# A change to a kernel

A Trainium2 kernel in raw Bass. Each change is traced through the code before it is run; then its result is given, and at the end why.

## The inputs

From the reference program:

~~~python
kernel_name = 'mk_decoder_postln_d1_seqx_r4_3c1b0a'
~~~

The reference program's inputs, by name, type and shape:

~~~text
x: float32 [16, 256, 256]
ctx_1024: float32 [16, 256, 256]
L0_attn_Wq: float32 [256, 256]
L0_attn_bq: float32 [256]
L0_attn_Wk: float32 [256, 256]
L0_attn_bk: float32 [256]
L0_attn_Wv: float32 [256, 256]
L0_attn_bv: float32 [256]
L0_attn_Wo: float32 [256, 256]
L0_attn_bo: float32 [256]
L0_xattn_in_proj_w: float32 [768, 256]
L0_xattn_in_proj_b: float32 [768]
L0_xattn_out_proj_w: float32 [256, 256]
L0_xattn_out_proj_b: float32 [256]
L0_ffn_router_weight: float32 [32, 256]
L0_ffn_router_bias: float32 [32]
L0_ffn_gate_w: float32 [32, 128, 256]
L0_ffn_up_w: float32 [32, 128, 256]
L0_ffn_down_w: float32 [32, 256, 128]
L0_ffn_shared_gate_w: float32 [256, 256]
L0_ffn_shared_up_w: float32 [256, 256]
L0_ffn_shared_down_w: float32 [256, 256]
~~~

## The kernel

This version passes the check below. Parts that the changes do not touch are left out, as marked.

~~~python
import numpy as np
import concourse.bass as bass
from concourse import mybir
from contextlib import ExitStack
import functools
P = 128
D = 256
DK = D // P
S = 256
T = S // P
H, HD = 16, 16
CH = 64
NP = H // 2
E, EI = 32, 128
# ... lines 15 to 18 left out
LN_EPS = 1e-5
BIG = 1e30
RW = D + 2
UNROLL = 8
ROWS = 16
YS = 4
# ... lines 25 to 39 stand in the diff
    *(f"{n}{u}" for n in ("st_rowa", "st_rowb") for u in range(2)),
    *(f"ld_row{u}" for u in range(ROWS)), *(f"st_y{u}" for u in range(YS)))
def quarters(rows, full):
    tails = range(E + 1)
    most = 0
    for n4 in tails:
# ... lines 46 to 56 left out
def shapes(nseq):
    n = nseq * S
# ... lines 59 to 61 left out
def slots(nseq):
    _, _, full, groups = shapes(nseq)
# ... lines 64 to 68 left out
def constants(nseq):
    n, region, full, groups = shapes(nseq)
# ... lines 71 to 89 left out
    at, out = 0, {}
    for name, a in zip(("ident", "before", "ones", "headmask", "denmask", "spread", "region", "upto", "number",
                        "part", "part32", "minus", "round", "nowhere"), parts):
        out[name] = (at, a.shape[1])
        at += a.shape[1]
    return out, np.concatenate([a.astype(np.float32) for a in parts], axis=1)
def build(nc, d, out):
    F32, I32 = mybir.dt.float32, mybir.dt.int32
    ALU, ACT, AX = mybir.AluOpType, mybir.ActivationFunctionType, mybir.AxisListType
    nseq = d["x"].shape[0]
    N, REGION, FULL, GROUPS = shapes(nseq)
    CC, _ = constants(nseq)
    TABLE = CC["number"][1]
    SLOTS = slots(nseq)
    BLOCKS = len(SLOTS)
    TILES = N // P
    routed = nc.dram_tensor("routed", (E * REGION, RW), F32).ap()
    y = nc.dram_tensor("y", (TOPK * N + BLOCKS * P, D), F32).ap()
    inner = nc.dram_tensor("inner", (P, nseq * DK * S), F32).ap()
    ctx = ExitStack()
    with ctx:
# ... lines 111 to 117 left out
        def c(name, rows=P):
            at, w = CC[name]
            return const[0:rows, at:at + w]
# ... lines 121 to 149 left out
        zrow = sb("zrow", [P, RW])
# ... lines 151 to 155 left out
        SHARE = E // nseq * 3 * D
        LATE = 3072 // SHARE
        def late(at, n):
            return w_flat[:, (nseq - LATE) * SHARE + at:(nseq - LATE) * SHARE + at + n]
# ... lines 160 to 205 left out
        row = [sa(f"row{u}", [P, TOPK, T, RW]) for u in range(2)]
# ... lines 207 to 239 left out
        rowsb = [sb(f"rowsb{u}", [P, RW]) for u in range(ROWS)]
# ... lines 241 to 249 left out
        hs_sb = sb("hs_sb", [P, nseq, DK, S])
# ... lines 251 to 257 left out
        SEM = {name: sem(name) for name in SEMAPHORES}
        def after(e, semaphore, value):
            if value > 0:
                e.wait_ge(semaphore, value)
# ... lines 262 to 279 left out
        def live(i):
            return 0 <= i < nseq
        def transpose(e, o, i):
            return e.transpose(o, i, ident)
        def pe_setup(e):
            e.wait_ge(SEM["v_zrow"], 1)
            for _ in range(5):
                e.matmul(bank[7][:, 0:D], zrow[:, 0:P], zrow[:, 0:D], start=True, stop=True)
            e.wait_ge(SEM["ld_qk"], 16 * 2)
# ... lines 289 to 301 left out
            e.wait_ge(SEM["ld_vo"], 16)
# ... lines 303 to 307 left out
        def pe_setup_out(e):
            e.wait_ge(SEM["ld_const"], 16 * 5)
            for j, w in enumerate((wo, w_cross[:, :, 3, :])):
                for k in range(DK):
                    e.matmul(bank[2][:, j * D:(j + 1) * D], rep[:, k, 1 + j, :], w[:, k, :],
                             start=k == 0, stop=False)
                m = e.matmul(bank[2][:, j * D:(j + 1) * D], c("ones", 1), bo_rows[:, j, :], start=False, stop=True)
# ... lines 315 to 321 stand in the diff
                                 start=k == 0, stop=k == DK - 1)
            m.then_inc(SEM["p_z"], 1)
        def pe_vo(e, i):
            after(e, SEM["a_v"], i)
            after(e, SEM["v_ve2"], i - 2)
            for t in range(T):
# ... lines 328 to 343 left out
            m.then_inc(SEM["p_prT"], 1)
        def pe_av1(e, i):
            e.wait_ge(SEM["a_prT"], i + 1)
            for t in range(T):
                for u in range(T):
                    m = e.matmul(bank[2][:, t * D:(t + 1) * D], prT[i % 2][:, t, u, :], vo[:, u, :],
# ... lines 350 to 355 stand in the diff
            m.then_inc(SEM["p_x1T"], 1)
        def pe_k(e, i):
            for db in range(DK):
                for k in range(DK):
                    m = e.matmul(bank[1][:, db * S:(db + 1) * S], w_cross[:, k, 1, db * P:(db + 1) * P],
                                 cT[:, k, :, 0:2, :], start=k == 0, stop=k == DK - 1)
            m.then_inc(SEM["p_k"], 1)
        def pe_v(e, i):
            e.wait_ge(SEM["ld_cT"], 16 * (i + 1))
            after(e, SEM["a_vo"], min(i + 1, nseq))
# ... lines 366 to 379 left out
        def pe_scores2(e, i):
            e.wait_ge(SEM["a_q"], i + 1)
            after(e, SEM["v_ve1"], min(i + 2, nseq))
            for t in range(T):
                for hf in range(DK):
                    for a in range(2):
                        for j in range(4):
                            ch, rows = 2 * t + a, slice(32 * j, 32 * j + 32)
                            at = (t * DK + hf) * 2 * CH
                            m = e.matmul(bank[0 + j][a * CH:(a + 1) * CH, at:at + 2 * CH],
                                         qT[rows, hf, ch * CH:(ch + 1) * CH],
                                         kM[i % 2][rows, hf, ch, :, :], start=True, stop=True)
            m.then_inc(SEM["p_s2"], 1)
        def pe_pTa(e, i):
            e.wait_ge(SEM["a_sha"], i + 1)
            after(e, SEM["v_shb"], min(i + 1, nseq))
# ... lines 396 to 407 left out
        def pe_den(e, i):
# ... lines 409 to 411 left out
            for n in range(NP):
                for t in range(T):
                    for a in range(2):
                        group = 32 * (2 * t + a)
                        m = e.matmul(bank[3][group:group + 32, 0:CH],
                                     c("denmask")[:, 62 * a + 30 - 2 * n:62 * a + 62 - 2 * n],
# ... lines 418 to 424 stand in the diff
                for g in range(DK):
                    for a in range(2):
                        at = slice(g * S + t * P + a * CH, g * S + t * P + (a + 1) * CH)
                        for j in range(4):
                            m = e.matmul(bank[6][32 * j:32 * j + 32, at], vM[i % 2][:, t, 4 * g + j, a * 2 * HD:(a + 1) * 2 * HD],
                                         own[t][:, 4 * g + j, a * CH:(a + 1) * CH], start=True, stop=True)
            m.then_inc(SEM["p_av2"], 1)
        def pe_spread(e, i):
            e.wait_ge(SEM["v_rden"], i + 1)
            for t in range(T):
                for a in range(2):
                    for g in range(DK):
                        at = slice(g * S + t * P + a * CH, g * S + t * P + (a + 1) * CH)
                        for j in range(4):
                            dims = (2 * t + a) * D + g * P + 32 * j
                            m = e.matmul(bank[3][32 * j:32 * j + 32, at], c("spread")[:, dims:dims + 32], rden[:, :],
                                         start=True, stop=True)
            m.then_inc(SEM["p_spread"], 1)
        def pe_out2(e, i):
            e.wait_ge(SEM["v_o"], i + 1)
            for t in range(T):
                for k in range(DK):
                    m = e.matmul(bank[6][:, t * D:(t + 1) * D], num[:, k, t * P:(t + 1) * P], w_cross[:, k, 3, :],
                                 start=k == 0, stop=k == DK - 1)
# ... lines 449 to 455 stand in the diff
            m.then_inc(SEM["p_x2T"], 1)
        def pe_router(e, i):
            e.wait_ge(SEM["a_x2T"], i + 1)
            e.wait_ge(SEM["ld_w"], 16 * 3)
            for t in range(T):
                for k in range(DK):
                    m = e.matmul(bank[7][:, t * E:(t + 1) * E], x2T[i % 2][:, k, t * P:(t + 1) * P], w_router[:, k, :],
# ... lines 463 to 478 stand in the diff
                                 x2T[i % 2][:, k, :], start=k == 0, stop=k == DK - 1)
            m.then_inc(SEM["p_su"], 1)
        def pe_rank(e, i):
            e.wait_ge(SEM["v_msel"], i + 1)
            f = lambda a: a[:, :, :].rearrange("p t x -> p (t x)")
            e.matmul(bank[5][:, 0:T * E], c("before"), f(msel), start=True, stop=False)
            m = e.matmul(bank[5][:, 0:T * E], c("ones"), f(macc), start=False, stop=True)
            m.then_inc(SEM["p_rank"], 1)
        def pe_tables(e):
            e.wait_ge(SEM["v_key"], nseq)
            e.wait_ge(SEM["v_hs"], nseq)
# ... lines 490 to 503 left out
            e.wait_ge(SEM["v_adr"], 1)
# ... lines 505 to 509 left out
        def pe_xbT(e, s):
# ... lines 511 to 513 left out
            m.then_inc(SEM["p_xbT"], 1)
        def pe_gu(e, s):
# ... lines 516 to 522 left out
            if kind == "Q":
                e.wait_ge(SEM["ld_wq"], 64 * (g + 1))
            for k in range(DK if kind == "Q" else 0):
                for q in range(4):
                    at = k * P + q * QR
                    m = e.matmul(o[q * QR:(q + 1) * QR, 0:2 * EI], xbT[s % 2][:, at:at + QR],
                                 w_mix[:, q, k * D:(k + 1) * D], start=k == 0, stop=k == DK - 1)
            m.then_inc(SEM["p_gu"], 1)
        def pe_hbT(e, s):
            e.wait_ge(SEM["v_hb"], s + 1)
            transpose(e, bank[2 + s % 4][:, 2 * EI:2 * EI + P], hb[s % 4][:, :]).then_inc(SEM["p_hbT"], 1)
        def pe_down(e, s, w):
            kind, g = SLOTS[s]
            o = bank[6 + s % 2]
            if kind == "F":
                e.wait_ge(SEM["v_hb"], s + 1)
# ... lines 539 to 548 left out
        def part(g, k):
# ... lines 550 to 552 left out
        def sync_out(e):
            for a in range(YS):
                e.wait_ge(SEM[f"st_y{a}"], 16 * ((BLOCKS - 1 - a) // YS + 1))
            for g, (j, n) in enumerate(OUTS):
                u = g % STEPS
                after(e, SEM[f"st_out{u}"], 16 * (g // STEPS))
# ... lines 559 to 561 left out
        def pe_out(e):
# ... lines 563 to 569 left out
            e.wait_ge(SEM["ld_hs"], 16)
# ... lines 571 to 577 left out
            for g in range(len(OUTS)):
# ... lines 579 to 582 left out
                for k in range(2):
                    m = e.matmul(sum_rows(g), ident, part(g, k), start=False, stop=k == 1)
                m.then_inc(SEM["p_sum"], 1)
        def vec_out(e, ch):
            def sums(g):
                u, n = g % STEPS, OUTS[g][1]
                e.wait_ge(SEM[f"ld_f{u}"], 16 * (g // STEPS + 1))
                ch(e.tensor_tensor(part(g, 3), part(g, 2), part(g, 3), ALU.add))
                e.wait_ge(SEM["p_sum"], g + 1)
                e.tensor_tensor(part(g, 3), sum_rows(g), part(g, 3), ALU.add).then_inc(SEM["v_sum"], 1)
# ... lines 593 to 599 left out
                e.tensor_scalar(fve[u][:, 0:n], fag[u][:, 0:n, 1], TOPK * TOPK * LN_EPS, None, ALU.add).then_inc(SEM["v_fve"], 1)
# ... lines 601 to 610 left out
        def pool_out(e):
            for g, (j, n) in enumerate(OUTS):
                u = g % STEPS
                e.wait_ge(SEM["v_fve"], g + 1)
# ... lines 615 to 623 left out
                e.wait_ge(SEM["a_norm"], g + 1)
                e.dma_start(out[j * P:(j + n) * P, :].rearrange("(t p) d -> p t d", p=P), f4[u][:, 0, 0:n, :])\
                    .then_inc(SEM[f"st_out{u}"], 16)
            for u in range(STEPS):
                e.wait_ge(SEM[f"st_out{u}"], 16 * ((len(OUTS) - 1 - u) // STEPS + 1))
        @blk.tensor
# ... lines 630 to 658 stand in the diff
                    pe_x1T(e, t - 1)
                if live(t - 2):
                    pe_pTb(e, t - 2)
                if live(t):
                    pe_k(e, t)
                if live(t):
# ... lines 665 to 668 left out
                    if t == 0:
                        e.wait_ge(SEM["v_setup"], 4)
                    pe_av1(e, t)
                if live(t - 2):
                    pe_av2(e, t - 2)
                if live(t - 2):
# ... lines 675 to 682 stand in the diff
            e.wait_ge(SEM["ld_we"], 16 * nseq)
            e.wait_ge(SEM["v_tab"], 1)
            w = values(mybir.EngineType.PE, 1, 0)
            pe_xbT(e, 0)
            pe_xbT(e, 1)
            pe_gu(e, 0)
# ... lines 689 to 704 left out
        def act_z(e, i):
            e.wait_ge(SEM["p_z"], i + 1)
# ... lines 707 to 717 left out
        def act_v(e, i):
            for t in range(T):
                for hh in range(2):
                    for a in range(2):
                        rows = slice((a ^ hh) * CH, ((a ^ hh) + 1) * CH)
                        at = (2 * a + hh) * HD
                        m = e.activation(vM[i % 2][rows, t, :, at:at + HD],
# ... lines 725 to 727 left out
        def act_vo(e, i):
            e.wait_ge(SEM["p_vo"], i + 1)
            e.wait_ge(SEM["v_r"], i + 1)
            for t in range(T):
                m = e.activation(vo[:, t, :], bank[(6, 4)[t]][:, 0:D], ACT.Copy)
            m.then_inc(SEM["a_vo"], 1)
        def act_tanh(e, i):
            e.wait_ge(SEM["p_s1"], i + 1)
            for t in range(T):
                e.activation(t12[:, 0, t, :], bank[5][:, t * S:(t + 1) * S], ACT.Tanh, scale=0.5, bias=r_half[i % 2][:, t:t + 1])
                m = e.activation(t12[:, 1, t, :], bank[5][:, t * S:(t + 1) * S], ACT.Tanh, bias=r_sb[i % 2][:, t:t + 1])
            m.then_inc(SEM["a_tanh"], 1)
# ... lines 740 to 751 left out
        def act_x2T(e, i):
            e.wait_ge(SEM["p_x2T"], i + 1)
            copy(e, x2T[i % 2][:, :, :].rearrange("p a b -> p (a b)"), bank[7][:, :], "a_x2T")
# ... lines 755 to 759 left out
        def act_sha(e, i):
            e.wait_ge(SEM["v_sha"], i + 1)
            f = sha[:, :, :].rearrange("p j x -> p (j x)")
            e.activation(f, f, ACT.Exp, scale=HD ** -0.5).then_inc(SEM["a_sha"], 1)
        def act_shb(e, i):
            f = shb[:, :, :].rearrange("p j x -> p (j x)")
            e.activation(f, f, ACT.Exp, scale=HD ** -0.5).then_inc(SEM["a_shb"], 1)
        def act_pTa(e, i):
            e.wait_ge(SEM["p_pTa"], i + 1)
            m = e.activation(sha[:, :, :].rearrange("p (h j) x -> p h (j x)", h=DK), banks[:, 1:3, :], ACT.Copy)
# ... lines 770 to 776 left out
        def act_norm1(e, i):
# ... lines 778 to 781 left out
            m.then_inc(SEM["a_x1"], 1)
        def act_row(e, i):
            after(e, SEM[f"st_rowa{i % 2}"], 16 * TOPK * (i // 2))
            after(e, SEM[f"st_rowb{i % 2}"], 16 * TOPK * (i // 2))
            e.activation(row[i % 2][:, :, :, 0:D],
                         x2[i % 2][:, :, :].rearrange("p (k t) d -> p k t d", k=1).to_broadcast([P, TOPK, T, D]), ACT.Copy)\
                .then_inc(SEM["a_row"], 1)
        def act_norm2(e, i):
            e.wait_ge(SEM["g_rs2"], i + 1)
            for t in range(T):
                m = e.activation(x2[i % 2][:, t, :], xc2[i % 2][:, t, :], ACT.Identity, scale=rs2[i % 2][:, t:t + 1],
                                 bias=nmr2[i % 2][:, t:t + 1])
            m.then_inc(SEM["a_x2"], 1)
        def act_sc(e, i):
            e.wait_ge(SEM["p_router"], i + 1)
            e.activation(sc[:, :, :].rearrange("p a b -> p (a b)"), bank[7][:, 0:T * E], ACT.Tanh, scale=0.5)\
# ... lines 798 to 804 stand in the diff
            e.wait_ge(SEM["p_xbT"], s + 1)
            copy(e, xbT[s % 2][:, :], bank[s % 2][:, 0:D], "a_xbT")
        def act_gb(e, s):
            e.wait_ge(SEM["p_gu"], s + 1)
            e.activation(gb[s % 4][:, :], bank[2 + s % 4][:, 0:EI], ACT.Tanh, scale=0.5).then_inc(SEM["a_gb"], 1)
        def act_hbT(e, s):
# ... lines 811 to 815 left out
            if kind == "F":
                if n % UNROLL == 0:
                    w.update(values(mybir.EngineType.Activation, 1, n))
                e.activation(wgu[s % WG][:, :], w_flat[:, bass.ds(w.pop(n), DK * D)], ACT.Copy)
        @blk.scalar
        def _(e):
# ... lines 822 to 864 stand in the diff
                    act_v(e, t)
            e.wait_ge(SEM["v_tab"], 1)
            e.wait_ge(SEM["ld_we"], 16 * nseq)
            w = {}
            act_wgu(e, 0, w)
            act_xbT(e, 0)
# ... lines 871 to 915 left out
        def vec_x1(e, i, ch):
            e.wait_ge(SEM["p_av1"], i + 1)
            e.wait_ge(SEM["g_xc"], i + 1)
# ... lines 919 to 924 left out
        def vec_mxa(e, i, ch):
            e.wait_ge(SEM["p_s2"], i + 1)
            m = e.tensor_reduce(mxa[:, :, :], banks[:, 0:4, 0:4 * CH].rearrange("p j (a b) -> p j a b", b=CH), AX.X, ALU.max)
            m.then_inc(SEM["v_mxa"], 1)
        def vec_sha(e, i, ch):
            e.wait_ge(SEM["v_mxa"], i + 1)
            most = mxa[:, :, :].rearrange("p j (c o) -> p j c o", o=1).to_broadcast([P, 4, 4, CH])
# ... lines 932 to 937 left out
        def vec_shb(e, i, ch):
            e.wait_ge(SEM["v_mxb"], i + 1)
            most = mxb[i % 2][:, :, :].rearrange("p j (c o) -> p j c o", o=1).to_broadcast([P, 4, 4, CH])
# ... lines 941 to 951 left out
        def vec_x2(e, i, ch):
            e.wait_ge(SEM["p_out2"], i + 1)
            e.wait_ge(SEM["g_xc2"], i + 1)
            f = xc2[i % 2][:, :, :].rearrange("p a b -> p (a b)")
            ch(e.tensor_tensor(f, bank[6][:, :], f, ALU.add))
            stats(e, ch, st2, ag2, neg2[i % 2], ve2[i % 2], "v_ve2", xc2[i % 2])
        def vec_route(e, i, ch):
            e.wait_ge(SEM["a_sc"], i + 1)
            ch(e.tensor_scalar(sc[:, :, :], sc[:, :, :], 0.5, 0.5, ALU.mult, ALU.add))
            rb = bias_router[:, :].rearrange("p (a b) -> p a b", a=1).to_broadcast([P, T, E])
            ch(e.tensor_tensor(sfc[:, :, :], sc[:, :, :], rb, ALU.add))
            for t in range(T):
                for g in range(GRP):
                    m = e.max(g8[:, t, g, :], sfc[:, t, g * GE:(g + 1) * GE])
            ch(m)
            ch(e.tensor_tensor(gs[:, :, 0:GRP], g8[:, :, :, 0], g8[:, :, :, 1], ALU.add))
            for t in range(T):
                m = e.max(gm[:, t, :], gs[:, t, :])
            ch(m)
            ch(e.tensor_copy(gv[:, :, 0:TOPG], gm[:, :, 0:TOPG]))
            for t in range(T):
                m = e.match_replace(gr[:, t, :], gv[:, t, :], gs[:, t, :], BIG)
            ch(m)
            ch(e.tensor_scalar(gsel[:, :, :], gr[:, :, 0:GRP], BIG, None, ALU.is_ge))
            for t in range(T):
                m = e.tensor_tensor(tmp[:, t, 0:E].rearrange("p (a b) -> p a b", a=GRP),
                                    sfc[:, t, :].rearrange("p (a b) -> p a b", a=GRP),
                                    gsel[:, t, :].rearrange("p (a b) -> p a b", b=1).to_broadcast([P, GRP, GE]),
                                    ALU.mult)
            ch(m)
            ch(e.tensor_scalar(tmp[:, :, 0:E], tmp[:, :, 0:E], 0.0, None, ALU.add))
            for t in range(T):
                m = e.max(em[:, t, :], tmp[:, t, 0:E])
            ch(m)
            ch(e.tensor_copy(ev[:, :, 0:TOPK], em[:, :, 0:TOPK]))
            for t in range(T):
                m = e.match_replace(er[:, t, :], ev[:, t, :], tmp[:, t, :], BIG)
            m.then_inc(SEM["v_route"], 1)
        def vec_choice(e, i, ch):
            e.wait_ge(SEM["v_route"], i + 1)
            ch(e.tensor_scalar(msel[:, :, :], er[:, :, 0:E], BIG, None, ALU.is_ge))
            for t in range(1, T):
                ch(e.tensor_tensor(macc[:, t, :], macc[:, t - 1, :], msel[:, t - 1, :], ALU.add))
            ch(e.tensor_tensor(wraw[:, :, :], sc[:, :, :], msel[:, :, :], ALU.mult))
            ch(e.tensor_reduce(wsum[:, :], wraw[:, :, :], AX.X, ALU.add))
            ch(e.tensor_scalar(wsum[:, :], wsum[:, :], 1e-20, None, ALU.add))
            ch(e.reciprocal(wsum[:, :], wsum[:, :]))
            for t in range(T):
                m = e.tensor_scalar(wraw[:, t, :], wraw[:, t, :], wsum[:, t:t + 1], 0.5 * TOPK * ROUTE_SCALE,
                                    ALU.mult, ALU.mult)
            m.then_inc(SEM["v_msel"], 1)
        def vec_hs1(e, i, ch):
            e.wait_ge(SEM["a_hg"], i + 1)
            f = hs[i % 2][:, :, :].rearrange("p a b -> p (a b)")
            e.scalar_tensor_tensor(f, f, 1.0, bank[6][:, :], ALU.add, ALU.mult).then_inc(SEM["v_h1"], 1)
        def vec_hs2(e, i, ch):
            e.wait_ge(SEM["p_su"], i + 1)
            f = hs[i % 2][:, :, :].rearrange("p a b -> p (a b)")
            e.scalar_tensor_tensor(f, f, 0.5 * TOPK, bank[7][:, :], ALU.mult, ALU.mult).then_inc(SEM["v_hs"], 1)
        def vec_key(e, i, ch):
            e.wait_ge(SEM["p_rank"], i + 1)
            rank = bank[5][:, 0:T * E].rearrange("p (a b) -> p a b", a=T)
            start = c("region").rearrange("p (a b) -> p a b", a=1).to_broadcast([P, T, E])
            ch(e.tensor_tensor(key[:, :, :], rank, start, ALU.add))
            ch(e.tensor_tensor(macc[:, 0, :], macc[:, T - 1, :], msel[:, T - 1, :], ALU.add))
            ch(e.tensor_tensor(key[:, :, :], key[:, :, :], msel[:, :, :], ALU.mult))
            for t in range(T):
                m = e.max(slot[:, t, :], key[:, t, :])
            ch(m)
            ch(e.tensor_tensor(mine[:, :, :, :],
                               key[:, :, :].rearrange("p t (k x) -> p t k x", k=1).to_broadcast([P, T, TOPK, E]),
                               slot[:, :, 0:TOPK].rearrange("p t (k x) -> p t k x", x=1).to_broadcast([P, T, TOPK, E]),
                               ALU.is_equal))
            ch(e.tensor_tensor(mine[:, :, :, :], mine[:, :, :, :],
                               wraw[:, :, :].rearrange("p t (k x) -> p t k x", k=1).to_broadcast([P, T, TOPK, E]),
                               ALU.mult))
            after(e, SEM[f"st_rowa{i % 2}"], 16 * TOPK * (i // 2))
            after(e, SEM[f"st_rowb{i % 2}"], 16 * TOPK * (i // 2))
            e.wait_ge(SEM["a_row"], i + 1)
            e.tensor_scalar(idx[i % 2][:, :, :], slot[:, :, 0:TOPK], -1.0, None, ALU.add)
            e.tensor_scalar(row[i % 2][:, :, :, D + 1].bitcast(I32), row[i % 2][:, :, :, D + 1].bitcast(I32), float(2 * T), None,
                            ALU.add)
            e.tensor_reduce(row[i % 2][:, :, :, D].rearrange("p k t -> p t k"), mine[:, :, :, :], AX.X, ALU.add)\
                .then_inc(SEM["v_key"], 1)
        def vec_tables(e, ch):
# ... lines 1037 to 1074 left out
            e.tensor_scalar(tab_i[:, 0, :], tab[:, 0, :], float(P), None, ALU.add).then_inc(SEM["v_adr"], 1)
            e.tensor_scalar(tab_i[:, 1, :], tab[:, 1, :], float(3 * D), None, ALU.mult).then_inc(SEM["v_tab"], 1)
            e.wait_ge(SEM["p_tab"], 5)
            e.scalar_tensor_tensor(away[:, full], bank[7][:, full], c("part")[:, 0:1], c("nowhere")[:, full],
# ... lines 1079 to 1081 left out
        def vec_hb(e, s):
            e.wait_ge(SEM["a_gb"], s + 1)
            e.scalar_tensor_tensor(hb1[s % 2][:, :], gb[s % 4][:, :], 1.0, bank[2 + s % 4][:, 0:EI],
                                   ALU.add, ALU.mult).then_inc(SEM["v_hb1"], 1)
            e.wait_ge(SEM["v_hb1"], s + 1)
            e.tensor_tensor(hb[s % 4][:, :], hb1[s % 2][:, :], bank[2 + s % 4][:, EI:2 * EI], ALU.mult)\
                .then_inc(SEM["v_hb"], 1)
        def vec_idx(e, s):
            kind, n = SLOTS[s]
            at = n if kind == "F" else FULL + n
            e.wait_ge(SEM[f"ld_row{s % ROWS}"], loads(s))
            e.tensor_tensor(idcol[s % ROWS][:, :], rowsb[s % ROWS][:, D + 1:RW].bitcast(I32), away[:, at:at + 1],
                            ALU.max)
        def vec_yb(e, s):
            e.wait_ge(SEM["p_down"], s + 1)
            after(e, SEM[f"st_y{s % YS}"], 16 * (s // YS))
# ... lines 1098 to 1100 left out
        def _(e):
            ch = Own(e, "v_own")
            e.memset(zrow[:, :], 0.0).then_inc(SEM["v_zrow"], 1)
# ... lines 1104 to 1113 left out
            e.wait_ge(SEM["ld_qk"], 16 * 2)
            for k in range(DK):
                for j, b in enumerate((b_attn[:, k, 0:1], b_attn[:, k, 2:3], b_attn[:, k, 3:4])):
                    m = e.tensor_scalar(rep[:, k, j, :], zrow[:, 0:P], b, None, ALU.add)
# ... lines 1118 to 1120 left out
                m = e.tensor_copy(g_qk[:, db, :], bank[4 * db][:, 0:D])
            m.then_inc(SEM["v_setup"], 1)
            for db in range(DK):
                e.tensor_copy(g_vo[:, db, D:D + 1], bank[4 * db][:, D:D + 1])
            e.wait_ge(SEM["p_setup"], 2)
            e.tensor_copy(g_bias[:, :, 0], bank[1][:, 0:DK]).then_inc(SEM["v_setup"], 1)
# ... lines 1127 to 1133 stand in the diff
                    vec_sha(e, t - 2, ch)
                if live(t - 2):
                    vec_mxb(e, t - 2, ch)
                if live(t):
                    vec_r(e, t, ch)
                if live(t - 2):
                    vec_shb(e, t - 2, ch)
                if t == 0:
# ... lines 1142 to 1146 left out
                    e.wait_ge(SEM["ld_const"], 16 * 5)
                    for k in range(DK):
                        for hh in range(2):
                            m = e.tensor_scalar(bk_masked[:, k, hh:hh + 1], c("headmask")[:, hh:hh + 1],
                                                b_cross[:, k, 1:2], None, ALU.mult)
                if live(t):
                    vec_th(e, t, ch)
                    if t == 0:
# ... lines 1155 to 1176 stand in the diff
            for s in range(2):
                vec_idx(e, s)
            vec_hb(e, 0)
            for s in range(BLOCKS):
                if s + 1 < BLOCKS:
                    vec_hb(e, s + 1)
# ... lines 1183 to 1186 left out
        def pool_xc(e, i):
            e.wait_ge(SEM["ld_x"], 16 * (i + 1))
            after(e, SEM["a_x1"], i)
            for t in range(T):
                m = e.tensor_tensor(xc[:, t, :], x_sb[:, t, :], c_out[:, 0, :], ALU.add)
            m.then_inc(SEM["g_xc"], 1)
# ... lines 1193 to 1197 left out
        def pool_rs2(e, i):
            e.wait_ge(SEM["v_ve2"], i + 1)
            e.tensor_tensor(rs2[i % 2][:, :], ve2[i % 2][:, :], half_neg[:, :], ALU.pow).then_inc(SEM["g_pow2"], 1)
            e.wait_ge(SEM["g_pow2"], i + 1)
            e.tensor_tensor(nmr2[i % 2][:, :], neg2[i % 2][:, :], rs2[i % 2][:, :], ALU.mult).then_inc(SEM["g_rs2"], 1)
        def pool_xc2(e, i):
            for t in range(T):
                m = e.tensor_tensor(xc2[i % 2][:, t, :], x1[i % 2][:, t, :], c_out[:, 1, :], ALU.add)
# ... lines 1206 to 1217 stand in the diff
        @blk.gpsimd
# ... lines 1219 to 1235 stand in the diff
                e.wait_ge(SEM["v_yb"], n + 1)
                e.indirect_dma_start(y, bass.IndirectOffsetOnAxis(ap=idcol[n % ROWS][:, :], axis=0), yb[n % YS][:, :],
                                     None).then_inc(SEM[f"st_y{n % YS}"], 16)
            pool_out(e)
        @blk.sync
        def _(e):
            def load_xT(e, i):
                after(e, SEM["p_s1"], i)
                e.dma_start(xT[:, :, :], d["xT"][bass.ds(i, 1), :, :].rearrange("a p (k s) -> p (a k) s", k=DK))\
                    .then_inc(SEM["ld_xT"], 16)
            def load_x(e, i):
                after(e, SEM["g_xc"], i)
                e.dma_start(x_sb[:, :, :], d["x"][bass.ds(i, 1), :, :].rearrange("a (t p) d -> p (a t) d", p=P))\
                    .then_inc(SEM["ld_x"], 16)
            def load_c(e, i):
                after(e, SEM["p_k"], i)
                e.dma_start(cT[:, :, :, :, :].rearrange("p k t a s -> p (k t a s)"),
                            d["ctxT"][bass.ds(i, 1), :, :].rearrange("a p s -> p (a s)"))\
                    .then_inc(SEM["ld_cT"], 16)
# ... lines 1255 to 1273 stand in the diff
            e.dma_start(wa[:, :, 2 * D + 1:], d["w_attn"][:, :, 2 * D + 1:]).then_inc(SEM["ld_vo"], 16)
            e.dma_start(const[:, :], d["const"]).then_inc(SEM["ld_const"], 16)
            e.dma_start(b_cross[:, :, :], d["b_cross"]).then_inc(SEM["ld_const"], 16)
            e.dma_start(bo_rows[:, :, :], d["bo_rows"]).then_inc(SEM["ld_const"], 16)
            e.dma_start(w_cross[:, :, :, :], d["w_cross"]).then_inc(SEM["ld_const"], 16)
            e.dma_start(bias_router[:, :], d["bias_router"]).then_inc(SEM["ld_const"], 16)
            load_c(e, 0)
            load_x(e, 0)
# ... lines 1282 to 1302 stand in the diff
                e.wait_ge(SEM[f"st_rowb{u}"], 16 * TOPK * nseq // 2)
            def load_wq(g, q):
                if q == 0 and g == 0:
                    e.wait_ge(SEM["v_tab"], 1)
                if q == 0 and g % 2 == 0:
                    wanted.update(values(mybir.EngineType.SP, 1, FULL + 4 * g))
                if q == 0 and g > 0:
                    e.wait_ge(SEM["p_down"], SLOTS.index(("Q", g - 1)) + 1)
                at = wanted.pop(FULL + 4 * g + q)
                e.dma_start(w_mix[:, q, :], d["w_expert"].rearrange("p e n -> p (e n)")[:, bass.ds(at, 3 * D)])                    .then_inc(SEM["ld_wq"], 16)
            at, wanted = {}, {}
            for s, (kind, n) in enumerate(SLOTS):
                if kind == "F" and n % UNROLL == 0:
                    at.update(values(mybir.EngineType.SP, 0, n))
                if kind == "Q" and n % 2 == 0:
                    at.update(values(mybir.EngineType.SP, 0, FULL + 4 * n))
                if s >= ROWS:
                    e.wait_ge(SEM[f"st_y{s % YS}"], 16 * ((s - ROWS) // YS + 1))
                if kind == "F":
                    e.dma_start(rowsb[s % ROWS][:, :], routed[bass.ds(at.pop(n), P), :])\
                        .then_inc(SEM[f"ld_row{s % ROWS}"], 16)
                else:
                    for q, a in enumerate(quarter(n)):
                        e.dma_start(rowsb[s % ROWS][q * QR:(q + 1) * QR, :], routed[bass.ds(at.pop(a), QR), :])\
                            .then_inc(SEM[f"ld_row{s % ROWS}"], 16)
                for q in range(4):
# ... lines 1329 to 1335 stand in the diff
           "w_shared_out", "w_expert")
def layouts(i):
    f = lambda n: np.asarray(i[n])
    rows = lambda w: w.reshape(DK, P, *w.shape[1:]).swapaxes(0, 1)
    x, ctx = f("x"), f("ctx_1024")
    cols = lambda a: a.transpose(0, 2, 1).reshape(-1, DK, P, S).transpose(0, 2, 1, 3).reshape(-1, P, DK * S)
# ... lines 1342 to 1375 left out
~~~

## The check

Each version is built for the chip and then run in the instruction-level simulator with its race detector on. The run must end, and the outputs must be finite and agree with the reference within bounds. A version can fail by a data race, a semaphore race, a deadlock, NaN or inf, wrong values, a read of memory that it has not written, or a refusal by the build. The simulator fills memory that was never written with NaN and refuses most reads of bytes that still belong to an earlier tile.

## Change 1, to the kernel above

~~~diff
--- before.py
+++ after.py
@@ -25,15 +25,14 @@
 FT = 2
 STEPS = 12
 QR = P // 4
-ZERO = (4, 5, 6, 7)
 VW = 2 * 2 * HD
 SEMAPHORES = (
     "a_gb", "a_hbT", "a_hg", "a_norm", "a_num", "a_pTb", "a_pr", "a_prT", "a_q", "a_row", "a_sc", "a_sha", "a_shb", "a_tanh",
     "a_v", "a_vo", "a_x1", "a_x1T", "a_x2", "a_x2T", "a_xbT", "a_z", "g_frs", "g_iota", "g_pow1", "g_pow2", "g_rs1",
-    "g_rs2", "g_xc", "g_xc2", "ld_cT", "ld_const", "ld_hs", "ld_qk", "ld_vo", "ld_w", "ld_wq", "ld_we", "ld_x", "ld_xT",
+    "g_rs2", "g_xc", "g_xc2", "ld_cT", "ld_const", "ld_hs", "ld_qk", "ld_vo", "ld_w", "st_hs0", "st_hs1", "ld_wq", "ld_we", "ld_x", "ld_xT",
     "p_av1", "p_av2", "p_den", "p_down", "p_gu", "p_hbT", "p_k", "p_out2", "p_pTa", "p_pTb", "p_prT", "p_q", "p_rank",
     "p_router", "p_s1", "p_s2", "p_setup", "p_sg", "p_spread", "p_su", "p_sum", "p_tab", "p_vo", "p_x1T", "p_x2T",
-    "p_xbT", "p_z", "st_hs", "st_zrow", "v_adr", "v_fve", "v_h1", "v_hb", "v_hb1", "v_hs", "v_key", "v_msel",
+    "p_xbT", "p_z", "st_zrow", "v_adr", "v_fve", "v_h1", "v_hb", "v_hb1", "v_hs", "v_key", "v_msel",
     "v_mx", "v_mxa", "v_mxb", "v_nblk", "v_nmr", "v_o", "v_onehot", "v_own", "v_place", "v_r", "v_rden", "v_rep", "v_route",
     "v_setup", "v_sha", "v_shb", "v_sum", "v_tab", "v_ve1", "v_ve2", "v_yb", "v_zrow",
     *(f"{n}{u}" for n in ("ld_f", "st_out") for u in range(STEPS)),
@@ -315,7 +314,7 @@
             m.then_inc(SEM["p_setup"], 1)
         def pe_z(e, i):
             e.wait_ge(SEM["ld_xT"], 16 * (i + 1))
-            after(e, SEM["v_key"], i - 4)
+            after(e, SEM["v_key"], i - 3)
             for db in range(DK):
                 for k in range(DK):
                     m = e.matmul(bank[5][:, db * S:(db + 1) * S], g_qk[:, k, db * P:(db + 1) * P], xT[:, k, :],
@@ -350,6 +349,7 @@
                                  start=u == 0, stop=u == T - 1)
             m.then_inc(SEM["p_av1"], 1)
         def pe_x1T(e, i):
+            e.wait_ge(SEM["a_x1"], i + 1)
             for k in range(DK):
                 for t in range(T):
                     m = transpose(e, bank[0][:, k * S + t * P:k * S + (t + 1) * P], x1[i % 2][:, t, k * P:(k + 1) * P])
@@ -418,7 +418,7 @@
                                      own[t][:, n, a * CH:(a + 1) * CH], start=n == 0, stop=n == NP - 1)
             m.then_inc(SEM["p_den"], 1)
         def pe_av2(e, i):
-            after(e, SEM["v_h1"], i - 1)
+            after(e, SEM["v_h1"], i)
             own = (sha[:, :, :].rearrange("p j x -> p (j x)").rearrange("p (n q) -> p n q", q=P),
                    shb[:, :, :].rearrange("p j x -> p (j x)").rearrange("p (n q) -> p n q", q=P))
             for t in range(T):
@@ -449,7 +449,7 @@
             m.then_inc(SEM["p_out2"], 1)
         def pe_x2T(e, i):
             e.wait_ge(SEM["a_x2"], i + 1)
-            after(e, SEM["v_hs"], i - 1)
+            after(e, SEM["v_hs"], i)
             for k in range(DK):
                 for t in range(T):
                     m = transpose(e, bank[7][:, k * S + t * P:k * S + (t + 1) * P], x2[i % 2][:, t, k * P:(k + 1) * P])
@@ -463,16 +463,14 @@
                                  start=k == 0, stop=k == DK - 1)
             m.then_inc(SEM["p_router"], 1)
         def pe_gate(e, i):
-            after(e, SEM["a_vo"], min(i + 5, nseq))
-            after(e, SEM["v_ve2"], min(i + 2, nseq))
+            after(e, SEM["a_vo"], min(i + 4, nseq))
             for b in range(DK):
                 for k in range(DK):
                     m = e.matmul(bank[6][:, b * S:(b + 1) * S], w_shared_in[:, k, 0 * P + b * P:1 * P + b * P],
                                  x2T[i % 2][:, k, :], start=k == 0, stop=k == DK - 1)
             m.then_inc(SEM["p_sg"], 1)
         def pe_up(e, i):
-            after(e, SEM["a_sc"], min(i + 2, nseq))
-            after(e, SEM["v_hs"], i)
+            e.wait_ge(SEM["a_sc"], i + 1)
             for b in range(DK):
                 for k in range(DK):
                     m = e.matmul(bank[7][:, b * S:(b + 1) * S], w_shared_in[:, k, 2 * P + b * P:3 * P + b * P],
@@ -630,29 +628,29 @@
         def _(e):
             pe_setup(e)
             e.wait_ge(SEM["v_setup"], 1)
-            for t in range(nseq + 6):
+            for t in range(nseq + 5):
                 if live(t - 2):
                     pe_scores2(e, t - 2)
-                if live(t - 4):
-                    pe_x2T(e, t - 4)
                 if live(t):
                     pe_z(e, t)
-                if live(t - 4):
-                    pe_router(e, t - 4)
                 if live(t):
                     if t == 0:
                         e.wait_ge(SEM["v_setup"], 3)
                     pe_vo(e, t)
+                if live(t - 3):
+                    pe_x2T(e, t - 3)
                 if live(t):
                     pe_scores1(e, t)
                     if t == 0:
                         pe_setup_out(e)
-                if live(t - 5):
-                    pe_up(e, t - 5)
+                if live(t - 3):
+                    pe_router(e, t - 3)
                 if live(t - 2):
                     pe_pTa(e, t - 2)
-                if live(t - 4):
-                    pe_gate(e, t - 4)
+                if live(t - 3):
+                    pe_gate(e, t - 3)
+                if live(t - 3):
+                    pe_up(e, t - 3)
                 if live(t):
                     pe_v(e, t)
                 if live(t - 1):
@@ -675,8 +673,8 @@
                     pe_spread(e, t - 2)
                 if live(t - 1):
                     pe_q(e, t - 1)
-                if live(t - 4):
-                    pe_rank(e, t - 4)
+                if live(t - 3):
+                    pe_rank(e, t - 3)
                 if live(t - 2):
                     pe_out2(e, t - 2)
             pe_tables(e)
@@ -798,7 +796,7 @@
                 .then_inc(SEM["a_sc"], 1)
         def act_gates(e, i):
             e.wait_ge(SEM["p_sg"], i + 1)
-            after(e, SEM["st_hs"], 16 * (i - 1))
+            after(e, SEM[f"st_hs{i % 2}"], 16 * (i // 2))
             e.activation(hs[i % 2][:, :, :].rearrange("p a b -> p (a b)"), bank[6][:, :], ACT.Tanh, scale=0.5)\
                 .then_inc(SEM["a_hg"], 1)
         def act_xbT(e, s):
@@ -822,43 +820,43 @@
             e.wait_ge(SEM["v_zrow"], 1)
             e.activation(t12[:, 0, 0, 0:1], zrow[:, 0:1], ACT.Tanh)
             e.wait_ge(SEM["v_setup"], 2)
-            for t in range(nseq + 6):
-                if live(t - 4):
-                    act_x2T(e, t - 4)
+            for t in range(nseq + 5):
                 if live(t):
                     act_z(e, t)
-                if live(t - 4):
-                    act_sc(e, t - 4)
+                if live(t - 3):
+                    act_norm2(e, t - 3)
+                if live(t - 2):
+                    act_sha(e, t - 2)
+                if live(t - 3):
+                    act_x2T(e, t - 3)
+                if live(t):
+                    act_vo(e, t)
+                if live(t):
+                    act_tanh(e, t)
+                if live(t - 3):
+                    act_sc(e, t - 3)
+                if live(t - 2):
+                    act_pTa(e, t - 2)
+                if live(t - 2):
+                    act_shb(e, t - 2)
                 if live(t - 1):
                     act_norm1(e, t - 1)
-                if live(t - 2):
-                    act_sha(e, t - 2)
-                if live(t):
-                    act_vo(e, t)
-                if live(t):
-                    act_tanh(e, t)
-                if live(t - 2):
-                    act_pTa(e, t - 2)
-                if live(t - 2):
-                    act_shb(e, t - 2)
                 if live(t):
                     act_pr(e, t)
-                if live(t - 4):
-                    act_gates(e, t - 4)
+                if live(t - 3):
+                    act_gates(e, t - 3)
                 if live(t - 2):
                     act_pTb(e, t - 2)
                 if live(t - 1):
                     act_x1T(e, t - 1)
                 if live(t):
                     act_prT(e, t)
-                if live(t - 4):
-                    act_row(e, t - 4)
+                if live(t - 3):
+                    act_row(e, t - 3)
                 if live(t - 2):
                     act_num(e, t - 2)
                 if live(t):
                     act_k(e, t)
-                if live(t - 3):
-                    act_norm2(e, t - 3)
                 if live(t - 1):
                     act_q(e, t - 1)
                 if live(t):
@@ -1127,7 +1125,7 @@
             e.wait_ge(SEM["p_setup"], 3)
             e.tensor_copy(g_vo[:, :, 0:D], bank[3][:, :].rearrange("p (a b) -> p a b", a=DK))
             e.tensor_copy(c_bqbk[:, :], bank[2][:, 0:1]).then_inc(SEM["v_setup"], 1)
-            for t in range(nseq + 6):
+            for t in range(nseq + 5):
                 if live(t - 2):
                     vec_mxa(e, t - 2, ch)
                 if live(t - 2):
@@ -1155,22 +1153,22 @@
                         e.wait_ge(SEM["p_setup"], 4)
                         e.tensor_copy(c_out[:, :, :].rearrange("p a b -> p (a b)"), bank[2][:, :])\
                             .then_inc(SEM["v_setup"], 1)
-                if live(t - 4):
-                    vec_route(e, t - 4, ch)
-                if live(t - 4):
-                    vec_hs1(e, t - 4, ch)
-                if live(t - 4):
-                    vec_choice(e, t - 4, ch)
+                if live(t - 3):
+                    vec_route(e, t - 3, ch)
+                if live(t - 3):
+                    vec_hs1(e, t - 3, ch)
+                if live(t - 3):
+                    vec_choice(e, t - 3, ch)
                 if live(t - 2):
                     vec_rden(e, t - 2, ch)
                 if live(t):
                     vec_x1(e, t, ch)
                 if live(t - 2):
                     vec_o(e, t - 2, ch)
-                if live(t - 5):
-                    vec_hs2(e, t - 5, ch)
-                if live(t - 4):
-                    vec_key(e, t - 4, ch)
+                if live(t - 3):
+                    vec_hs2(e, t - 3, ch)
+                if live(t - 3):
+                    vec_key(e, t - 3, ch)
                 if live(t - 2):
                     vec_x2(e, t - 2, ch)
             vec_tables(e, ch)
@@ -1206,12 +1204,12 @@
             m.then_inc(SEM["g_xc2"], 1)
         def pool_scattera(e, i):
             e.wait_ge(SEM["v_key"], i + 1)
-            after(e, SEM["p_s2"], min(i + 4, nseq))
+            after(e, SEM["p_s2"], min(i + 3, nseq))
             for k in range(TOPK):
                 e.indirect_dma_start(routed, bass.IndirectOffsetOnAxis(ap=idx[i % 2][:, 0, k:k + 1], axis=0),
                                      row[i % 2][:, k, 0, :], None).then_inc(SEM[f"st_rowa{i % 2}"], 16)
         def pool_scatterb(e, i):
-            after(e, SEM["p_s2"], min(i + 5, nseq))
+            after(e, SEM["p_s2"], min(i + 4, nseq))
             for k in range(TOPK):
                 e.indirect_dma_start(routed, bass.IndirectOffsetOnAxis(ap=idx[i % 2][:, 1, k:k + 1], axis=0),
                                      row[i % 2][:, k, 1, :], None).then_inc(SEM[f"st_rowb{i % 2}"], 16)
@@ -1219,17 +1217,17 @@
         def _(e):
             e.iota(dest_id[:, :, :], [[N, TOPK], [1, T]], base=-2 * T, channel_multiplier=TILES).then_inc(SEM["g_iota"], 1)
             e.wait_ge(SEM["v_setup"], 4)
-            for t in range(nseq + 6):
-                if live(t - 6):
-                    pool_scatterb(e, t - 6)
+            for t in range(nseq + 5):
+                if live(t - 3):
+                    pool_rs2(e, t - 3)
                 if live(t - 5):
-                    pool_scattera(e, t - 5)
+                    pool_scatterb(e, t - 5)
+                if live(t - 4):
+                    pool_scattera(e, t - 4)
                 if live(t):
                     pool_xc(e, t)
                 if live(t - 2):
                     pool_xc2(e, t - 2)
-                if live(t - 3):
-                    pool_rs2(e, t - 3)
                 if live(t):
                     pool_rs1(e, t)
             for n in range(BLOCKS):
@@ -1255,19 +1253,18 @@
             def store_hs(e, i):
                 e.wait_ge(SEM["v_hs"], i + 1)
                 e.dma_start(inner[:, i * DK * S:(i + 1) * DK * S], hs[i % 2][:, :, :].rearrange("p k s -> p (k s)"))\
-                    .then_inc(SEM["st_hs"], 16)
+                    .then_inc(SEM[f"st_hs{i % 2}"], 16)
             def load_rest(e, i):
-                if i in ZERO:
-                    part = E // len(ZERO)
-                    at = ZERO.index(i) * part
-                    e.dma_start(routed.rearrange("(e r) w -> r e w", e=E)[0:P, at:at + part, :],
-                                zrow[:, :].rearrange("p (e w) -> p e w", e=1).to_broadcast([P, part, RW]))\
-                        .then_inc(SEM["st_zrow"], 16)
                 if i == nseq - LATE:
                     e.wait_ge(SEM["p_s2"], nseq)
                 e.dma_start(w_flat[:, bass.ds(i * SHARE, SHARE)],
                             d["w_expert"].rearrange("p e n -> p (e n)")[:, bass.ds(i * SHARE, SHARE)])\
                     .then_inc(SEM["ld_we"], 16)
+            def store_zero(e, i):
+                part = E // nseq
+                e.dma_start(routed.rearrange("(e r) w -> r e w", e=E)[0:P, i * part:(i + 1) * part, :],
+                            zrow[:, :].rearrange("p (e w) -> p e w", e=1).to_broadcast([P, part, RW]))\
+                    .then_inc(SEM["st_zrow"], 16)
             e.dma_start(wa[:, :, 0:2 * D + 1], d["w_attn"][:, :, 0:2 * D + 1]).then_inc(SEM["ld_qk"], 16)
             e.dma_start(b_attn[:, :, :], d["b_attn"]).then_inc(SEM["ld_qk"], 16)
             load_xT(e, 0)
@@ -1282,21 +1279,23 @@
             e.dma_start(w_router[:, :, :], d["w_router"]).then_inc(SEM["ld_w"], 16)
             e.dma_start(w_shared_in[:, :, :], d["w_shared_in"]).then_inc(SEM["ld_w"], 16)
             e.dma_start(w_shared_out[:, :, :], d["w_shared_out"]).then_inc(SEM["ld_w"], 16)
-            for t in range(nseq + 6):
+            for t in range(nseq + 5):
                 if live(t) and t > 0:
                     load_xT(e, t)
                 if live(t) and t > 0:
                     load_x(e, t)
+                if live(t - 2):
+                    store_zero(e, t - 2)
                 if live(t) and t > 0:
                     load_c(e, t)
-                if live(t - 6):
-                    store_hs(e, t - 6)
+                if live(t - 4):
+                    store_hs(e, t - 4)
                 if 0 < t <= nseq - LATE:
                     load_rest(e, t - 1)
                 if nseq < t <= nseq + LATE:
                     load_rest(e, t - 1 - LATE)
             e.wait_ge(SEM["v_adr"], 1)
-            e.wait_ge(SEM["st_zrow"], 16 * len(ZERO))
+            e.wait_ge(SEM["st_zrow"], 16 * nseq)
             for u in range(2):
                 e.wait_ge(SEM[f"st_rowa{u}"], 16 * TOPK * nseq // 2)
             for u in range(2):
@@ -1329,7 +1328,8 @@
                     if s > q and SLOTS[s - 1 - q][0] == "Q":
                         load_wq(SLOTS[s - 1 - q][1], q)
                 if s == ROWS:
-                    e.wait_ge(SEM["st_hs"], 16 * nseq)
+                    for u in range(2):
+                        e.wait_ge(SEM[f"st_hs{u}"], 16 * nseq // 2)
                     e.dma_start(hs_sb[:, :, :, :].rearrange("p i k s -> p (i k s)"), inner[:, :]).then_inc(SEM["ld_hs"], 16)
             sync_out(e)
 _SHARED = ("w_attn", "b_attn", "b_cross", "bo_rows", "w_cross", "bias_router", "w_router", "w_shared_in",
~~~

### Trace

1. Hunks in order.
- Constants: `ZERO` removed; `st_hs` replaced by `st_hs0`, `st_hs1`.
- `pe_z`: `v_key` target i-4 becomes i-3 (bank 5).
- `pe_x1T`: new wait `a_x1` ≥ i+1 (bank 0).
- `pe_av2`: `v_h1` i-1 becomes i (bank 6).
- `pe_x2T`: `v_hs` i-1 becomes i (bank 7).
- `pe_gate`: `a_vo` i+5 becomes i+4, `v_ve2` wait removed (bank 6). `pe_up`: only `a_sc` ≥ i+1 remains (bank 7).
- PE loop: nseq+5 trips; x2T, router, gate, up and rank all at t-3; x2T after vo.
- ACT: `act_gates` waits on the parity semaphore; loop reordered, norm2 early, norm1 later.
- Vector: route, hs1, choice, hs2, key at t-3.
- Pool: `p_s2` targets lowered; rs2 first; scattera t-4, scatterb t-5.
- Sync: `store_zero(t-2)`, `store_hs(t-4)`, totals changed.

2. Trip counts. The latest stage is scatterb at t-5; the last trip nseq+4 gives nseq-1. store_hs ends at nseq+3 and stage t-3 at nseq+2. Nothing is dropped.

3. Bank 5. `pe_z(t)` overwrites what `pe_rank(t-4)` left in trip t-1, read by `vec_key(t-4)`. With t=4, rank(0) ran in trip 3 and z(4) waits `v_key` ≥ 1. With t=7 it waits for 4, which is key(3). `pe_rank(t-3)` overwrites what `pe_prT(t)` left, read by `act_prT(t)`; `pe_av1(t)` already waited `a_prT` ≥ t+1. Ordered.

4. Bank 7. Order in a trip: x2T, router, up, all i=t-3. Is x2T(i) safe from hs2(i-1)? up(i-1) ran in trip t-1, and x2T waits `v_hs` ≥ i: hs2(0..i-1) done. router waits `a_x2T` ≥ i+1 before overwriting the transpose. up waits `a_sc` ≥ i+1, so `act_sc` has finished reading. The removed `v_hs` wait in up is carried by x2T.

5. Bank 6. Order: vo(t), gate(t-3), av2(t-2), out2(t-2). vo(t) waits `v_ve2` ≥ t-2, so x2(t-3) has read out2(t-3). gate(i) waits `a_vo` ≥ i+4 = t+1, so vo(t) is read; `act_vo` itself waits `v_r`. In the tail, vo is absent, so does anything cover vec_x2(t-3) after the `v_ve2` wait left gate? x2T(i) waits `a_x2` ≥ i+1; norm2(i) follows `g_rs2`, which follows `v_ve2` ≥ i+1. At t=nseq+2 this gives nseq. av2(i) waits `v_h1` ≥ i = t-2, meaning hs1(t-3), and hs1 waits `a_hg`, so both readers of the gate product are done. That closes bank 6.

6. hs1 to hs2 now share a trip, and hs2 updates the bytes hs1 wrote on the same engine. The Trainium skill (VectorE) says DRAIN does not make such a read safe without a semaphore or an intervening operation. Is there one in trip nseq+2, where rden, x1 and o are not live? `vec_choice` sits between, with several `ch(...)` operations, such as the one on `e.reciprocal(wsum...)`. Those semaphore steps come after hs1 on a strict FIFO, as the final `ch(m)` of a group of maxes already relies upon. `Own` itself is among lines left out, but its use before each dependent operation shows a completion wait. hs2 is covered.

7. hs buffers. gates(i) waits `st_hs{i%2}` ≥ 16*(i//2): i=2 waits 16 on st_hs0 for store 0; i=3 waits 16 on st_hs1; i=7 waits 48 for stores 1, 3, 5. store i+2 cannot issue before `v_hs`, which follows gates(i+2), so one DMA per semaphore is in flight. The final wait is 16*nseq//2 each, the full count.

8. Single buffers. `sc`: act_sc(i) overwrites what choice(i-1) reads. x2T(i) waited `v_hs` ≥ i and hs2(i-1) follows choice(i-1). `msel`, `macc`: choice(i) follows key(i-1), which waited `p_rank`. `x2T[i%2]`: PE gate/up(i-2) precede x2T(i) whose `p_x2T` ACT waits.

9. Pool. `pool_xc2(i)` prints no wait. It reads x1(i): at t=i+2, pool_xc(t) waits `a_x1` ≥ t. At t=nseq+1 xc is dead; scattera(nseq-3) waits `p_s2` ≥ nseq, and scores2(nseq-1) waited `a_q` ≥ nseq, which descends from x1. It overwrites xc2[i%2], read by norm2(i-2). scattera(t-4)=scattera(i-2) waits `v_key` ≥ i-1, which passes through a_sc and a_x2 for i-2. Good. rs2[i%2] is reused behind scattera(i-2) of the previous trip, the same chain. x1 rewritten by norm1(i) at trip i+1: ACT passed norm2(i-2), whose `g_rs2` follows vec_x2(i-2), which waited g_xc2. ve2/neg2: vec_x2(i) waits g_xc2(i+1), after Pool's rs2(i-1).

10. Deadlock, trip t. ACT norm2(t-3) blocks sha, x2T and vo. It needs rs2(t-3), first in Pool trip t, which needs vec_x2(t-3) of trip t-1. Pool trip t-1 ends with rs1(t-1), needing vec_x1(t-1) of trip t-1. PE: scores2, z (act_z precedes norm2), vo, x2T after norm2, scores1, router after act x2T, pTa after sha, gate after vo, up after sc. ACT pTa follows sc. norm1(t-1) needs only earlier Pool work, then pe_x1T(t-1) proceeds. vec_hs1(t-3) needs gates, after norm1 and pr. av2 needs v_h1, and ACT's pTb, x1T and prT sit before av2's products. rank needs msel, after hs1. key needs a_row(t-3), which needs scatterb(t-5) in Pool trip t, ahead of every Pool wait on key(t-3). gates(t-3) needs store_hs(t-5), Sync trip t-1. No cycle in the printed waits.

11. Zero stores. `zrow` is read by Sync at t=2: load_xT(2) waited `p_s1` ≥ 2, and PE waited `v_zrow`. The parts are E//nseq each, nseq of them; `ld_we` shares presuppose that this divides. `st_zrow` waits 16*nseq. Do they overlap scatters into `routed`? Pool waits on no `st_zrow` in either version: formerly four stores sat at trips 5 to 8 with scatters from trip 5. The zeroed rows are 0:P of each expert's region; slot starts come from `c("region")`, whose lines are left out, so disjointness is not printed. The change neither moves these rows nor adds a new kind of overlap.

12. Late w_flat. load_rest(nseq-LATE) still waits `p_s2` ≥ nseq; stages that moved moved earlier. The overlaid buffer names are left out. Row ids use i%2 increments, unchanged.

13. Weighing: each shifted stage has a matching shifted count. The riskiest access is pe_gate on bank 6 without `v_ve2`; `e.wait_ge(SEM["a_x2"], i + 1)` in pe_x2T closes it. Residual doubt lies in the omitted lines. The forecast is a pass.

Verdict before the run: it passes the check (chance of passing: 84 in 100).

### Result

The version passed the check. It also gave the right result on a Trainium2 chip.

## Why change 1 passed

A near version failed with a semaphore race:

~~~text
SemaphoreRace: Activation (I-7405) waits for semaphore $167 st_hs >= 192, which can be met by SP (I-14156) (incremented it to 192) and also by SP (I-14159) (incremented it to 208): on hardware the wait may pass after either.
~~~

From that version to this one:

~~~diff
--- before.py
+++ after.py
@@ -30,8 +30,8 @@
     "a_gb", "a_hbT", "a_hg", "a_norm", "a_num", "a_pTb", "a_pr", "a_prT", "a_q", "a_row", "a_sc", "a_sha", "a_shb", "a_tanh",
     "a_v", "a_vo", "a_x1", "a_x1T", "a_x2", "a_x2T", "a_xbT", "a_z", "g_frs", "g_iota", "g_pow1", "g_pow2", "g_rs1",
-    "g_rs2", "g_xc", "g_xc2", "ld_cT", "ld_const", "ld_hs", "ld_qk", "ld_vo", "ld_w", "ld_wq", "ld_we", "ld_x", "ld_xT",
+    "g_rs2", "g_xc", "g_xc2", "ld_cT", "ld_const", "ld_hs", "ld_qk", "ld_vo", "ld_w", "st_hs0", "st_hs1", "ld_wq", "ld_we", "ld_x", "ld_xT",
     "p_av1", "p_av2", "p_den", "p_down", "p_gu", "p_hbT", "p_k", "p_out2", "p_pTa", "p_pTb", "p_prT", "p_q", "p_rank",
     "p_router", "p_s1", "p_s2", "p_setup", "p_sg", "p_spread", "p_su", "p_sum", "p_tab", "p_vo", "p_x1T", "p_x2T",
-    "p_xbT", "p_z", "st_hs", "st_zrow", "v_adr", "v_fve", "v_h1", "v_hb", "v_hb1", "v_hs", "v_key", "v_msel",
+    "p_xbT", "p_z", "st_zrow", "v_adr", "v_fve", "v_h1", "v_hb", "v_hb1", "v_hs", "v_key", "v_msel",
     "v_mx", "v_mxa", "v_mxb", "v_nblk", "v_nmr", "v_o", "v_onehot", "v_own", "v_place", "v_r", "v_rden", "v_rep", "v_route",
     "v_setup", "v_sha", "v_shb", "v_sum", "v_tab", "v_ve1", "v_ve2", "v_yb", "v_zrow",
@@ -797,5 +797,5 @@
         def act_gates(e, i):
             e.wait_ge(SEM["p_sg"], i + 1)
-            after(e, SEM["st_hs"], 16 * (i - 1))
+            after(e, SEM[f"st_hs{i % 2}"], 16 * (i // 2))
             e.activation(hs[i % 2][:, :, :].rearrange("p a b -> p (a b)"), bank[6][:, :], ACT.Tanh, scale=0.5)\
                 .then_inc(SEM["a_hg"], 1)
@@ -1254,5 +1254,5 @@
                 e.wait_ge(SEM["v_hs"], i + 1)
                 e.dma_start(inner[:, i * DK * S:(i + 1) * DK * S], hs[i % 2][:, :, :].rearrange("p k s -> p (k s)"))\
-                    .then_inc(SEM["st_hs"], 16)
+                    .then_inc(SEM[f"st_hs{i % 2}"], 16)
             def load_rest(e, i):
                 if i == nseq - LATE:
@@ -1329,5 +1329,6 @@
                         load_wq(SLOTS[s - 1 - q][1], q)
                 if s == ROWS:
-                    e.wait_ge(SEM["st_hs"], 16 * nseq)
+                    for u in range(2):
+                        e.wait_ge(SEM[f"st_hs{u}"], 16 * nseq // 2)
                     e.dma_start(hs_sb[:, :, :, :].rearrange("p i k s -> p (i k s)"), inner[:, :]).then_inc(SEM["ld_hs"], 16)
             sync_out(e)
~~~

The easiest place to break was the reuse of `hs[i % 2]`. `act_gates(i)` must follow the store of i-2. In the kernel before the change, `store_hs(i-1)` needed `vec_hs2(i-1)`, which stood behind `vec_hs1(i)` in the same trip and so behind `act_gates(i)`. The single count had no later store in flight. Moving hs2 to t-3 puts `vec_hs2(i-1)` a trip before `act_gates(i)`, so stores i-2 and i-1 can be in flight together.

The near version still waited with `after(e, SEM["st_hs"], 16 * (i - 1))`. The message's 192 is 16 * 12, so i = 13. The 12th store (i = 11) brings the count to 192 and the 13th (i = 12) to 208, and the wait may be met by either. The message states that rule. The Trainium skill (DMA) gives the reason: each DMA's engines post their increments independently, so two DMAs sharing a semaphore can fill each other's count.

The passing version waits on `SEM[f"st_hs{i % 2}"]` for `16 * (i // 2)`. For i = 13 that is 96 on `st_hs1`, the six stores 1 to 11. The next increment there is store 13, which needs `v_hs` ≥ 14 and so follows `act_gates(13)`. Store 12 counts on `st_hs0`.

The trace in hindsight. The forecast was right. Step 7 decided it: it found that store i+2 follows gates(i+2), "so one DMA per semaphore is in flight". It did not say why the old single count would have stopped working, and step 13 ranked `pe_gate` on bank 6 as riskiest instead.

Step 12 is false where it says "stages that moved moved earlier": `act_norm1(t - 1)` stays in its trip but now comes after `act_shb`, where it stood before `act_sha`, and step 1 had noted it as later.

Step 6 leaned on the left-out `Own`, step 11 on the left-out `region` table, and step 12 on left-out overlay names. The pass, in the simulator and on the chip, shows no failure from the zero stores or the hs1 to hs2 update; it does not prove the left-out lines.

To carry over. When a pipeline stage is moved to an earlier trip, check for each DMA completion semaphore whether the next store on it can now issue before the wait for the previous one has passed. If it can, and it is not ordered after the completion of the previous store either, the wait can race; giving each buffer in flight its own semaphore and count is one cure.
